# A change to a kernel

A Trainium2 kernel in Tile for eight cores. Each change is traced through the code before it is run; then its result is given, and at the end why.

## The inputs

From the reference program:

~~~python
kernel_name = 'mk_seq_postln_d1_jaxref_r4_962933'
~~~

The reference program's inputs, by name, type and shape, before any split over the cores:

~~~text
L0_attn_x: bfloat16 [1, 4096, 256]
L0_attn_Wqkv: bfloat16 [256, 768]
L0_attn_bqkv: bfloat16 [768]
L0_attn_gamma_q: bfloat16 [256]
L0_attn_beta_q: bfloat16 [256]
L0_attn_gamma_k: bfloat16 [256]
L0_attn_beta_k: bfloat16 [256]
L0_attn_Wo: bfloat16 [256, 256]
L0_attn_bo: bfloat16 [256]
L0_ffn_sg_w: bfloat16 [512, 256]
L0_ffn_su_w: bfloat16 [512, 256]
L0_ffn_sd_w: bfloat16 [256, 512]
L0_ffn_router_w: bfloat16 [8, 256]
L0_ffn_routing_bias: bfloat16 [8]
L0_ffn_wg: bfloat16 [8, 512, 256]
L0_ffn_wu: bfloat16 [8, 512, 256]
L0_ffn_wd: bfloat16 [8, 256, 512]
~~~

## The kernel

This version passes the check below. Parts that the changes do not touch are left out, as marked.

~~~python
import ml_dtypes
import numpy as np
import concourse.bass as bass
import concourse.tile as tile
from concourse import libnrt, mybir
from concourse.dve_ops import TENSOR_MUL_SAT
BF = mybir.dt.bfloat16
F32 = mybir.dt.float32
ACTF = mybir.ActivationFunctionType
OP = mybir.AluOpType
RANKS = ("core_a", "core_b", "hbm")
P = 128
NT = 4
H = 16
D = 16
G = D + 1
WSH = 384
WEX = 3072
def input_shard_spec():
    return {
        "L0_attn_x": (None, RANKS, None),
        "L0_ffn_sg_w": (RANKS, None),
        "L0_ffn_su_w": (RANKS, None),
        "L0_ffn_sd_w": (RANKS, None),
        "L0_ffn_wg": (RANKS, None, None),
        "L0_ffn_wu": (RANKS, None, None),
        "L0_ffn_wd": (RANKS, None, None),
    }
# ... lines 29 to 39 left out
    offs, parts, at = {}, [], 0
# ... lines 41 to 45 left out
def _rank_table():
    r = np.arange(8)[:, None, None]
    p = np.arange(P)[None, :, None]
    m = np.arange(P)[None, None, :]
    return ((p % 16 == m % 16) & (p // 16 < r)).astype(ml_dtypes.bfloat16).reshape(8 * P, P)
def kernel(tc: tile.TileContext, ins: dict, outs: list) -> None:
# ... lines 52 to 61 left out
    FH = mybir.dt.float16
# ... lines 63 to 86 left out
    V, S, T, GP = nc.vector, nc.scalar, nc.tensor, nc.gpsimd
    def values(eng, ap, lo_, hi_):
        _, v = nc.values_load_multi_w_load_instructions(
            ap,
            engines=[eng.engine],
            min_val=lo_,
            max_val=hi_,
            skip_runtime_bounds_check_because="a sum of 512 one-hot rows, floored where it is an extent",
        )
        return v
    ones = {}
    for eng, k in ((T, "pe"), (S, "act"), (V, "dve")):
# ... lines 99 to 105 left out
    with contextlib.ExitStack() as st:
# ... lines 107 to 109 left out
        psum = st.enter_context(tc.psum_pool(name="psum", bufs=1))
        def bank(i, shape, dt, name):
            return psum.tile(shape, dt, name=name, tag="bank%d" % i, offset=2048 * i)
        def ct(shape, dt, name):
            return cst.tile(shape, dt, name=name)
        xs = ct([P, NT, 256], BF, "xs")
        wqkv = ct([P, 2, 768], BF, "wqkv")
        C = ct([P, tab.shape[1]], BF, "C")
# ... lines 118 to 170 left out
        rbb = ct([P, 8], BF, "rbb")
# ... lines 172 to 176 left out
        iota8, blk8, tok, late = i8s[:, 0:8], i8s[:, 16:24], i8s[:, 24:28], i8s[:, 28:36]
        ios = ct([P, 288], FH, "ios")
        nc.sync.dma_start(out=ios[:], in_=io[:, :])
        io128, ifold, io32 = ios[:, 0:128], ios[:, 128:256], ios[:, 256:288]
        idf = ct([P, P], F32, "idf")
        def cc_(k):
            a, n = offs[k]
            return C[:, a : a + n]
# ... lines 185 to 213 left out
        def heat(i, n):
            wp = bank(i, [P, 512], F32, name="warmp")
            for _ in range(n):
                T.matmul(wp[:], warm[:, 0:P], warm[:], start=True, stop=True, skip_group_check=True)
# ... lines 218 to 239 left out
        def root(i):
            S.activation(rs[:, i], mv[:, i, :, 1], ACTF.Sqrt, scale=256.0 / 255.0)
        def rstd(i):
            V.tensor_scalar(rs[:, i], rs[:, i], 1e-6, None, OP.add)
            V.reciprocal(rs[:, i], rs[:, i])
        def bstat(i, tb):
            V.bn_stats(bs[:, i, tb, :], src[i, tb])
        def baggr(i, tb):
            V.bn_aggr(mv[:, i, tb, :], bs[:, i, tb, :])
        def normed(i, tb):
            if i == 1 and tb < 3:
                S.activation(
                    xn[:, i, tb, :], src[i, tb], ACTF.Identity, bias=nm[:, tb : tb + 1], scale=rs[:, i, tb : tb + 1]
                )
            else:
                V.tensor_scalar(
                    xn[:, i, tb, :], src[i, tb], mv[:, i, tb, 0:1], rs[:, i, tb : tb + 1], OP.subtract, OP.mult
                )
        def flip(i, b):
            tp = bank(b, [P, 2, 512], BF, name="tpn")
            for tb in range(NT):
                for hf in range(2):
                    T.transpose(tp[:, hf, tb * P : (tb + 1) * P], xn[:, i, tb, hf * P : (hf + 1) * P], ident)
            return tp
        def square(i, hf, tp):
            S.activation(
                (qF, kT)[i][:, hf, :],
                tp[:, hf, :],
                ACTF.Square,
                bias=gcf[:, i, 1, hf : hf + 1],
                scale=gcf[:, i, 0, hf : hf + 1],
            )
        def parity(hf):
            for pr in range(2):
                V.tensor_scalar(qT[:, pr, hf, :], qF[:, hf, :], pq[:, pr : pr + 1], None, OP.mult)
# ... lines 275 to 281 left out
        inc_w = []
        def wflip(n, b):
            wtps[n] = bank(b, [P, 512], BF, name="wtp")
            for i, s in enumerate(pieces[n][1]):
                T.transpose(wtps[n][:, i * P : (i + 1) * P], s, ident)
        def wout(n, on_act=True):
            base = pieces[n][0]
            (S.copy if on_act else V.tensor_copy)(wmine[:, base : base + 512], wtps[n][:])
        def wsend(n):
            a, b = n * 1024, (n + 1) * 1024
            inc_w.append(
                cc.remote_dma_broadcast_einops(
                    wall[:, :, a:b], wmine[:, a:b], remote_sem=sem_w[n], repeat="R p f -> S p R f"
                )
            )
        def proj_kv(tb):
            ts = slice(tb * P, (tb + 1) * P)
            kv = bank(tb, [P, 512], F32, name="kv")
            kvs.append(kv)
            src[1, tb] = kv[:, 0:256]
            T.matmul(kv[:], xT[:, 0, ts], wqkv[:, 0, 256:768], start=True, stop=False)
            T.matmul(kv[:], xT[:, 1, ts], wqkv[:, 1, 256:768], start=False, stop=False)
            T.matmul(kv[:], cc_("row0"), bq[:, 256:768], start=False, stop=True)
        def proj_q(tb):
            ts = slice(tb * P, (tb + 1) * P)
            qp = bank(4 + tb, [P, 256], F32, name="qp")
            src[0, tb] = qp[:]
            T.matmul(qp[:], cc_("row0"), bq[:, 0:256], start=True, stop=False)
            T.matmul(qp[:], xT[:, 0, ts], wqkv[:, 0, 0:256], start=False, stop=False)
            T.matmul(qp[:], xT[:, 1, ts], wqkv[:, 1, 0:256], start=False, stop=True)
        def values_out(tb):
            S.copy(vaug[:, tb, :, 0:D], kvs[tb][:, 256:512].rearrange("p (h g) -> p h g", h=H))
        for tb in range(NT):
            proj_kv(tb)
        for tb in range(NT):
            proj_q(tb)
        for tb in range(NT):
# ... lines 319 to 323 left out
        rstd(1)
        V.scalar_tensor_tensor(nm[:], mv[:, 1, :, 0], -1.0, rs[:, 1], OP.mult, OP.mult)
        for tb in range(1, NT):
            bstat(0, tb)
        for tb in range(NT):
# ... lines 329 to 335 left out
        for tb in range(NT):
            normed(0, tb)
        GP.tensor_copy(gcf[:], gc[:])
        heat(0, 3)
        tk = flip(1, 1)
        for hf in range(2):
            square(1, hf, tk)
        wflip(0, 3)
        wflip(1, 0)
        kbs = []
        for hf in range(2):
            kb = bank((2, 5)[hf], [P, NT, P], BF, name="kb")
            kbs.append(kb)
            for tb in range(NT):
                T.transpose(kb[:, tb, :], kT[:, hf, tb * P : (tb + 1) * P], ident)
# ... lines 351 to 355 left out
        kvm = ct([P, 2, 8 * G], BF, "kvm")
        blk2 = cc_("block").unsqueeze(1).to_broadcast([P, 2, 8 * G])
        def local_state(dst, t2, first, last):
            for hf in range(2):
                T.matmul(
                    dst[:, hf, :],
                    kn[:, t2, hf * P : (hf + 1) * P],
                    vaug[:, t2, hf * 8 : hf * 8 + 8, :],
                    start=first and hf == 0,
                    stop=last,
                    skip_group_check=True,
                )
# ... lines 368 to 381 left out
        for b in range(4):
            T.transpose(wsp[:, 256 + b * 32 : 256 + (b + 1) * 32], sdn[:, b * P : (b + 1) * P], ident[0:32, 0:32])
        wout(0, False)
        wout(1, False)
        V.tensor_tensor(kvm[:], kt[:], blk2, OP.mult)
        sp = bank(3, [P, 2 * 8 * G], F32, name="sp")
        T.matmul(sp[:], cc_("fold"), kvm[:], start=True, stop=True)
# ... lines 389 to 393 left out
        inc_h = cc.remote_dma_broadcast_einops(wsh[:], wshm[:], remote_sem=sem_h, repeat="R p f -> S p R f")
        wsend(0)
        cc.wait_inc(sem_s, inc_s, acquire=[sall[:]])
        cc.wait_inc(sem_h, inc_h, acquire=[wsh[:]])
        causal4 = cc_("causal").unsqueeze(1).to_broadcast([P, 4, P])
        pTs = [ct([P, H, P], BF, "pT%d" % i) for i in range(NT)]
        kvl = ct([P, NT, 2, 8 * G], BF, "kvl")
# ... lines 401 to 403 left out
        at = ct([P, NT, H, D], BF, "at")
# ... lines 405 to 411 left out
        ACT_TILES = ((0, 2), (0, 2, 3), (0, 1, 2), (0, 2))
        def scores(tb, pair):
            ts = slice(tb * P, (tb + 1) * P)
            js = (2 * pair, 2 * pair + 1)
            base = 2 * pair
            scs = [bank(base + j % 2, [P, 4, P], F32, name="sc") for j in js]
            for n in range(4):
                hf, pr = n // 2, n % 2
                for j, sc in zip(js, scs):
                    rows = slice(32 * j, 32 * j + 32)
                    T.matmul(sc[:, n, :], kT[rows, hf, ts], qT[rows, pr, hf, ts], start=True, stop=True)
            for j, sc in zip(js, scs):
                dst = pTs[tb][:, 4 * j : 4 * j + 4, :]
                if j in ACT_TILES[tb]:
                    S.copy(dst, sc[:])
                    GP.affine_select(dst, dst, [[0, 4], [1, P]], OP.is_ge, 0.0, base=0, channel_multiplier=-1)
                else:
                    V.tensor_tensor(dst, sc[:], causal4, OP.mult)
        pres = {}
        def earlier(tb):
            pres[tb] = bank(4 + tb, [P, 2, 8 * G], F32, name="pre")
            for t2 in range(tb):
                local_state(pres[tb], t2, t2 == 0, False)
        def prefix(tb):
            T.matmul(pres[tb][:], rm[:], sall[:], start=tb == 0, stop=True, skip_group_check=True)
        def masked(tb):
            V.tensor_tensor(kvl[:, tb], pres[tb][:], blk2, OP.mult)
        tail = {}
        def st1(tb):
            ts = slice(tb * P, (tb + 1) * P)
            o = bank(4 + tb, [P, H, G], F32, name="o")
            tail[tb] = o
            for n in range(H):
                j, hf, pr = n // 4, (n % 4) // 2, n % 2
                h = hf * 8 + 2 * j + pr
                T.matmul(o[:, h, :], pTs[tb][:, n, :], vaug[:, tb, h, :], start=n == 0, stop=False, skip_group_check=True)
            for hf in range(2):
                T.matmul(
                    o[:, hf * 8 : hf * 8 + 8, :], qF[:, hf, ts], kvl[:, tb, hf, :],
                    start=False, stop=hf == 1, skip_group_check=True,
                )
        def stz(tbs):
            for tb in tbs:
                V.tensor_scalar(z[:, tb], tail[tb][:, :, D], 1e-6, None, OP.add)
            for tb in tbs:
                V.reciprocal(z[:, tb], z[:, tb])
        def sto(tbs):
            for tb in tbs:
                V.tensor_tensor(
                    at[:, tb], tail[tb][:, :, 0:D], z[:, tb].unsqueeze(2).to_broadcast([P, H, D]), OP.mult
                )
        def st2(tb):
            tp = bank(4 + tb, [P, 256], BF, name="atp")
            for hf in range(2):
                T.transpose(tp[:, hf * P : (hf + 1) * P], at[:, tb, hf * 8 : hf * 8 + 8, :], ident)
            S.copy(aT[:, tb], tp[:].rearrange("p (h t) -> p h t", h=2))
        def st3(tb):
            r = bank(4 + tb, [P, 256], F32, name="prj")
            tail[tb] = r
            T.matmul(r[:], cc_("row0"), bo[:], start=True, stop=False)
            T.matmul(r[:], ident, xs[:, tb, :], start=False, stop=False)
            T.matmul(r[:], aT[:, tb, 0, :], wo[:, 0, :], start=False, stop=False)
            T.matmul(r[:], aT[:, tb, 1, :], wo[:, 1, :], start=False, stop=True)
        def stb(tb):
            V.bn_stats(lbs[:, tb, :], tail[tb][:])
        def sta(tb):
            V.bn_aggr(lmv[:, tb, :], lbs[:, tb, :])
        def sqrt2(p):
            S.activation(lrs[:, 2 * p : 2 * p + 2], lmv[:, 2 * p : 2 * p + 2, 1], ACTF.Sqrt, bias=eps[:])
        def rcp2(p):
            t2 = slice(2 * p, 2 * p + 2)
            V.reciprocal(lrs[:, t2], lrs[:, t2])
            if p == 0:
                V.scalar_tensor_tensor(lnm[:, t2], lmv[:, t2, 0], -1.0, lrs[:, t2], OP.mult, OP.mult)
        def st4(tb, on_act):
            r = tail[tb]
            if on_act:
                S.activation(
                    x1[:, tb, :], r[:], ACTF.Identity, bias=lnm[:, tb : tb + 1], scale=lrs[:, tb : tb + 1]
                )
            else:
                V.tensor_scalar(
                    x1[:, tb, :], r[:], lmv[:, tb, 0:1], lrs[:, tb : tb + 1], OP.subtract, OP.mult
                )
        I32 = mybir.dt.int32
        def newton(w, tag):
            a, h, t = (ct([P, 2], F32, tag + n) for n in "aht")
            t2 = slice(2 * w, 2 * w + 2)
            var, mean, r = lmv[:, t2, 1], lmv[:, t2, 0], lrs[:, t2]
            todo = [
                lambda: V.tensor_scalar(a[:], var, 1e-5, None, OP.add),
                lambda: V.tensor_scalar(h[:], var, 1e-5, -0.5, OP.add, OP.mult),
                lambda: V.tensor_scalar(r.bitcast(I32), a[:].bitcast(I32), -0.5, float(0x5F3759DF), OP.mult, OP.add),
            ]
            for _ in range(2):
                todo += [
                    lambda: V.tensor_tensor(t[:], r, r, OP.mult),
                    lambda: V.tensor_tensor(t[:], t[:], h[:], OP.mult),
                    lambda: V.scalar_tensor_tensor(r, t[:], 1.5, r, OP.add, OP.mult),
                ]
            todo.append(lambda: V.scalar_tensor_tensor(lnm[:, t2], mean, -1.0, r, OP.mult, OP.mult))
            return todo
        def st5(tb):
            ts = slice(tb * P, (tb + 1) * P)
            tp = bank(4 + tb, [P, 2, P], F32, name="xtp")
            for hf in range(2):
                T.transpose(tp[:, hf, :], x1[:, tb, hf * P : (hf + 1) * P], idf[:])
            hv = hi[:, ts, :].rearrange("p t h -> p h t")
            S.copy(hv, tp[:])
            tail[tb] = tp
        def stl(tb):
            ts = slice(tb * P, (tb + 1) * P)
            hv = hi[:, ts, :].rearrange("p t h -> p h t")
            V.tensor_tensor(lo[:, ts, :].rearrange("p t h -> p h t"), tail[tb][:], hv, OP.subtract)
        def st6(tb):
            ts = slice(tb * P, (tb + 1) * P)
            for n, (s_, hf) in enumerate([(hi, 0), (hi, 1), (lo, 0), (lo, 1)]):
                T.matmul(lgs[tb // 2][:, tb % 2, :], s_[:, ts, hf], rwT[:, hf, :], start=n == 0, stop=n == 3)
        U32 = mybir.dt.uint32
        lgs = [None, None]
        rtp = bank(2, [P, 16], BF, name="rtp")
        for hf in range(2):
            T.transpose(rtp[:, hf * 8 : hf * 8 + 8], rwn[:, hf * P : (hf + 1) * P], ident[0:8, 0:8])
        S.copy(rwT[:], rtp[:].rearrange("p (h e) -> p h e", h=2))
        earlier(0)
        earlier(1)
        scores(0, 0)
        scores(0, 1)
        wflip(2, 6)
        wflip(3, 7)
        prefix(0)
        prefix(1)
        masked(0)
        masked(1)
        scores(1, 0)
        scores(1, 1)
        wout(2)
        wout(3)
        wsend(1)
        scores(2, 0)
        st1(0)
        st1(1)
        stz((0, 1))
        sto((0, 1))
        scores(2, 1)
        for tb in (2, 3):
            earlier(tb)
        for tb in (2, 3):
            prefix(tb)
        st2(0)
        st2(1)
        masked(2)
        masked(3)
        scores(3, 0)
        scores(3, 1)
        st3(0)
        st3(1)
        wflip(4, 0)
        wflip(5, 1)
        wout(4)
        stb(0)
        stb(1)
        sta(0)
        sta(1)
        sqrt2(0)
        rcp2(0)
        S.activation(dummy[:], lrs[:, 0:1], ACTF.Silu)
        st4(0, False)
        st4(1, False)
        st1(2)
        st5(0)
        st5(1)
        stl(0)
        stl(1)
        st1(3)
        wout(5)
        wsend(2)
        lgs[0] = bank(0, [P, 2, 8], F32, name="lg")
        st6(0)
        st6(1)
        stz((2, 3))
        wsg = ct([P, 2, 2, 8, 64], BF, "wsg")
        for hf in range(2):
            for which in range(2):
                a = hf * P + which * 64
                GP.tensor_copy(wsg[:, which, hf], wsh[:, :, a : a + 64])
        hTs = pTs[0].rearrange("p (b n) t -> p b (n t)", b=4)
        ssl = pTs[1].rearrange("p (b n) t -> p b (n t)", b=4)
        def shared_up(w, b, k):
            t2 = slice(256 * w, 256 * w + 256)
            ps = bank(k, [P, 2, 256], F32, name="sgu_ps")
            for which in range(2):
                for hf in range(2):
                    T.matmul(
                        ps[:, which, :], wsg[:, which, hf, 2 * b : 2 * b + 2, :], hi[:, t2, hf],
                        start=hf == 0, stop=hf == 1, skip_group_check=True,
                    )
            S.activation(ssl[:, b, t2], ps[:, 0, :], ACTF.Silu)
            return lambda: V.tensor_tensor(hTs[:, b, t2], ps[:, 1, :], ssl[:, b, t2], OP.mult)
        hi32 = hi[:].rearrange("p t h -> p (t h)").bitcast(U32)
        yT32 = [t[:, 0:514, :].rearrange("p t h -> p (t h)").bitcast(U32) for t in yTs]
        R = [{}, {}]
        BANKS = ({"rk": 1, "wp": 2, "ip": 3, "iq": 0, "cp": 5}, {"rk": 5, "wp": 5, "ip": 5, "iq": 5, "cp": 6})
        wB = ct([P, NT, 2, P, 2], BF, "wB")
        i8b = iota8.unsqueeze(1).unsqueeze(1).to_broadcast([P, 2, 2, 8])
        for w in range(2):
            for n, sh, dt in (
                ("pb", [P, 2, 8], F32),
                ("ps", [P, 2, 8], F32),
                ("mx", [P, 2, 8], F32),
                ("mi", [P, 2, 8], U32),
                ("mif", [P, 2, 2], F32),
                ("oh", [P, 2, 2, 8], BF),
                ("ohs", [P, 2, 8], BF),
                ("ogt", [P, 2, 2, 8], BF),
                ("m16", [P, 4], F32),
                ("R2", [P, 2, 8], F32),
                ("pt", [P, 2, 2, 8], F32),
                ("pos", [P, 4], F32),
                ("cnt", [1, 8], mybir.dt.uint16),
                ("offi", [1, 8], mybir.dt.uint16),
                ("sm", [P, 2], F32),
                ("fi", [P, 4], I32),
                ("fl", [P, 4], F32),
                ("kr", [P, 4], F32),
                ("off", [P, 8], F32),
                ("w2", [P, 2, 2], BF),
                ("key", [P, 4], F32),
                ("B", [P, 4, 16], FH),
                ("A", [P, 4, P], FH),
                ("iw", [P, 8, 16], FH),
                ("idx", [P, 129], mybir.dt.uint16),
                ("R3", [P, 2, 8], F32),
                ("pc", [P, 4], F32),
                ("dd", [P, 2, 2, 8], FH),
                ("cidx", [P, 33], mybir.dt.uint16),
            ):
                R[w][n] = ct(sh, dt, n + str(w))
            GP.memset(R[w]["idx"][:, 128:129], 0)
            GP.memset(R[w]["cidx"][:, 32:33], 0)
        def choose(w):
            r = R[w]
            pb, ps, mx, mi, mif = (r[n] for n in ("pb", "ps", "mx", "mi", "mif"))
            V.scalar_tensor_tensor(
                pb[:], lgs[w][:], 1e-30, rbb[:].unsqueeze(1).to_broadcast([P, 2, 8]), OP.add, OP.add
            )
            S.activation(ps[:], pb[:], ACTF.Silu)
            V.reciprocal(pb[:], pb[:])
            V.tensor_tensor(ps[:], ps[:], pb[:], OP.mult)
            for b in range(2):
                V.max(mx[:, b, :], ps[:, b, :])
            for b in range(2):
                V.max_index(mi[:, b, :], mx[:, b, :], ps[:, b, :])
            V.tensor_copy(mif[:], mi[:, :, 0:2].rearrange("p b c -> p c b"))
            mib = mif[:].unsqueeze(3).to_broadcast([P, 2, 2, 8])
            V.tensor_tensor(r["oh"][:], i8b, mib, OP.is_equal)
            V.tensor_tensor(r["ohs"][:], r["oh"][:, 0], r["oh"][:, 1], OP.add)
            V.tensor_tensor(r["ogt"][:], i8b, mib, OP.is_gt)
            V.tensor_scalar(r["m16"][:], mif[:].rearrange("p c b -> p (c b)"), 16.0, None, OP.mult)
        def ranks(w):
            r = R[w]
            rk = bank(BANKS[w]["rk"], [P, 4, 8], F32, name="rk")
            r["rk"] = rk
            T.matmul(rk[:, 0:2, :], cc_("strict"), r["ohs"][:], start=True, stop=False, skip_group_check=True)
            for b in range(2):
                T.matmul(
                    rk[:, b + 1 : 3, :],
                    cc_("ones"),
                    r["ohs"][:, b, :].unsqueeze(1).to_broadcast([P, 2 - b, 8]),
                    start=False, stop=False, skip_group_check=True,
                )
            for i in range(4):
                T.matmul(
                    rk[:, 3, :], cc_("ones"), r["ogt"][:, i // 2, i % 2, :],
                    start=False, stop=i == 3, skip_group_check=True,
                )
        def keys(w):
            r = R[w]
            rk, oh, mx = r["rk"], r["oh"], r["mx"]
            V.tensor_tensor(r["pt"][:], oh[:], rk[:, 0:2, :].unsqueeze(1).to_broadcast([P, 2, 2, 8]), OP.mult)
            V.tensor_copy(r["R2"][:], rk[:, 0:2, :])
            V.tensor_reduce(r["pos"][:], r["pt"][:], axis=mybir.AxisListType.X, op=OP.add)
            V.tensor_scalar(r["cnt"][:], rk[0:1, 2, :], 1.0, None, OP.max)
            V.tensor_tensor(r["sm"][:], mx[:, :, 0], mx[:, :, 1], OP.add)
            V.tensor_scalar(r["fi"][:], r["pos"][:], 1.0 / 16.0, -0.46875, OP.mult, OP.add)
            V.tensor_tensor(r["kr"][:], r["pos"][:], r["m16"][:], OP.add)
            V.reciprocal(r["sm"][:], r["sm"][:])
            V.tensor_copy(r["fl"][:], r["fi"][:])
            V.tensor_tensor(r["off"][:], rk[:, 3, :], late, OP.add)
            V.tensor_tensor(
                r["w2"][:], mx[:, :, 0:2].rearrange("p b c -> p c b"),
                r["sm"][:].unsqueeze(1).to_broadcast([P, 2, 2]), OP.mult,
            )
            V.scalar_tensor_tensor(r["key"][:], r["fl"][:], -16.0, r["kr"][:], OP.mult, OP.add)
            V.tensor_copy(r["offi"][:], r["off"][0:1, :])
            A, B = r["A"], r["B"]
            V.tensor_tensor(
                B[:], io32[:, 0:16].unsqueeze(1).to_broadcast([P, 4, 16]),
                r["fl"][:].unsqueeze(2).to_broadcast([P, 4, 16]), OP.is_equal,
            )
            GP.tensor_scalar(A[:, 3, :], io128, r["key"][:, 3:4], None, OP.is_equal)
            for i in range(3):
                V.tensor_scalar(A[:, i, :], io128, r["key"][:, i : i + 1], None, OP.is_equal)
                if i == 0:
                    bv = B[:].rearrange("p (c b) r -> p c b r", c=2)
                    V.tensor_tensor(
                        bv, bv, tok[:, 0:2].unsqueeze(1).unsqueeze(3).to_broadcast([P, 2, 2, 16]), OP.mult
                    )
        def weight_rows(w):
            r = R[w]
            wp = bank(BANKS[w]["wp"], [P, 512], F32, name="wp")
            for i in range(4):
                T.matmul(
                    wp[:, i * P : (i + 1) * P], r["w2"][:, i // 2, i % 2 : i % 2 + 1].to_broadcast([P, P]), ident,
                    start=True, stop=True,
                )
            r["wrow"] = wk.tile([P, 512], BF, name="wrow")
            S.copy(r["wrow"][:], wp[:])
        def weights_wide(w):
            for c in range(2):
                GP.tensor_copy(
                    wB[:, 2 * w : 2 * w + 2, c],
                    R[w]["wrow"][:, c * 256 : c * 256 + 256]
                    .rearrange("p (b t) -> p b t", b=2)
                    .unsqueeze(3)
                    .to_broadcast([P, 2, P, 2]),
                )
        def slots(w):
            r = R[w]
            ip = bank(BANKS[w]["ip"], [P, 16], F32, name="ip")
            for i in range(4):
                T.matmul(ip[:], r["A"][:, i, :], r["B"][:, i, :], start=i == 0, stop=i == 3)
            V.tensor_tensor(
                r["iw"][:], ip[:].unsqueeze(1).to_broadcast([P, 8, 16]),
                blk8.unsqueeze(2).to_broadcast([P, 8, 16]), OP.mult,
            )
        def slot_index(w):
            r = R[w]
            iq = bank(BANKS[w]["iq"], [P, 128], F32, name="iq")
            T.matmul(iq[:], ifold, r["iw"][:], start=True, stop=True)
            V.tensor_copy(r["idx"][:, 0:128], iq[:])
        def combine_rows(w):
            r = R[w]
            V.tensor_tensor(r["R3"][:], r["R2"][:], r["off"][:].unsqueeze(1).to_broadcast([P, 2, 8]), OP.add)
            V.tensor_tensor(
                r["pt"][:], r["oh"][:], r["R3"][:].unsqueeze(1).to_broadcast([P, 2, 2, 8]), OP.mult
            )
            V.tensor_reduce(r["pc"][:], r["pt"][:], axis=mybir.AxisListType.X, op=OP.add)
            V.tensor_tensor(
                r["dd"][:],
                blk8.unsqueeze(1).unsqueeze(1).to_broadcast([P, 2, 2, 8]),
                r["pc"][:].rearrange("p (c b) -> p b c", c=2).unsqueeze(3).to_broadcast([P, 2, 2, 8]),
                OP.mult,
            )
        def combine_index(w):
            cp = bank(BANKS[w]["cp"], [P, 32], F32, name="cp")
            T.matmul(cp[:], ifold, R[w]["dd"][:], start=True, stop=True)
            V.tensor_copy(R[w]["cidx"][:, 0:32], cp[:])
        order = [1, 2, 3, 4, 5, 6, 7, 0]
        entries = [(w, e) for w in range(2) for e in order]
        xes = {}
        def dispatch(w, e):
            xe = xep.tile([P, 258, 2], BF, name="xe")
            GP.indirect_copy(
                xe[:].rearrange("p t h -> p (t h)").bitcast(U32),
                hi32[:, 256 * w : 256 * w + 256],
                R[w]["idx"][:, e * 16 : e * 16 + 17],
                True,
            )
            xes[w, e] = xe
        regs = {}
        def extents(eng, k, w):
            ns = values(eng, R[w]["cnt"][0:1, :], 1, 256)
            o1, o2, half = ones[k]
            unit = (o1, o1)
            for e in range(0, 8, 2):
                i = 16 * w + 2 * e
                if k == "pe":
                    shapes = [[(s_, n), unit, unit, unit] for n in ns[e : e + 2] for s_ in (o1, o2)]
                    each = 2
                elif k == "act":
                    shapes = [
                        f for n in ns[e : e + 2] for f in ([(o1, n), (half, o2), unit, unit], [(o2, n), (o1, o2), unit, unit])
                    ]
                    each = 2
                else:
                    shapes = [[(o1, n), unit, unit, unit] for n in ns[e : e + 2]]
                    each = 1
                r = [eng.shape_register(i + j) for j in range(2 * each)]
                eng.move_shape(r, shapes)
                regs[k, w, e], regs[k, w, e + 1] = r[0:each], r[each:]
        offr = [None, None]
        choose(0)
        ranks(0)
        sto((2, 3))
        st2(2)
        st2(3)
        keys(0)
        st3(2)
        stb(2)
        slots(0)
        slot_index(0)
        st3(3)
        extents(T, "pe", 0)
        extents(S, "act", 0)
        for e in order:
            dispatch(0, e)
        stb(3)
        sta(2)
        sta(3)
        extents(V, "dve", 0)
        weight_rows(0)
        for i in range(3):
            cc.wait_inc(sem_w[i], inc_w[i], acquire=[wall[:, :, i * 1024 : (i + 1) * 1024]])
        offr[0] = values(GP, R[0]["offi"][0:1, :], 0, 514)
        turn = [0]
        drip = newton(1, "n1")
        def up(w, e):
            xe = xes[w, e]
            p1, p2 = regs["pe", w, e]
            a1 = regs["act", w, e][0]
            v1 = regs["dve", w, e][0]
            hT = wk.tile([P, 4, 256], BF, name="hT", bufs=3)
            for b2 in range(2):
                k = turn[0] % (2 if w == 0 else 3)
                turn[0] += 1
                gu = [bank(2 * k + which, [P, 2, 256], F32, name="gu") for which in range(2)]
                for which in range(2):
                    for i in range(2):
                        for hf in range(2):
                            a = which * 1024 + hf * 512 + (2 * b2 + i) * P
                            T.matmul(
                                gu[which][:, i, :].shape_from_register(p1),
                                wall[:, e, a : a + P],
                                xe[:, 0:256, hf].shape_from_register(p2),
                                start=hf == 0,
                                stop=hf == 1,
                                skip_group_check=True,
                            )
                sl = wk.tile([P, 2, 256], BF, name="sl", bufs=4)
                S.activation(sl[:].shape_from_register(a1), gu[0][:].shape_from_register(a1), ACTF.Silu)
                for i in range(2):
                    V.custom_op(
                        TENSOR_MUL_SAT,
                        out=hT[:, 2 * b2 + i, :].shape_from_register(v1),
                        in0=gu[1][:, i, :].shape_from_register(v1),
                        in1=sl[:, i, :].shape_from_register(v1),
                        s0=3.3895e38,
                        s1=-3.3895e38,
                    )
                    for f in drip[0:2]:
                        f()
                    del drip[0:2]
            return hT
        def down(n):
            w, e = entries[n]
            hT = hts[n]
            p1, p2 = regs["pe", w, e]
            y = bank(7 if n == 15 else 4 if n < 7 else 6, [P, 2, 256], F32, name="y")
            for hf in range(2):
                for b in range(4):
                    a = 2048 + b * 256 + hf * P
                    T.matmul(
                        y[:, hf, :].shape_from_register(p1),
                        wall[:, e, a : a + P],
                        hT[:, b, :].shape_from_register(p1),
                        start=b == 0,
                        stop=b == 3,
                        skip_group_check=True,
                    )
            dst = yS[n % 4] if e else yTs[w][:, 0:256, :]
            a1, a2 = regs["act", w, e]
            S.activation(
                dst[:].rearrange("p t h -> p h t").shape_from_register(a2), y[:].shape_from_register(a1), ACTF.Copy
            )
            if e:
                GP.tensor_copy(
                    yTs[w][:].rearrange("p t h -> p (t h)").bitcast(U32)[:, bass.ds(offr[w][e], 256)],
                    yS[n % 4].rearrange("p t h -> p (t h)").bitcast(U32),
                )
        raccs = {}
        def base(tb, acc, first):
            raccs[tb] = acc
            ts = slice(tb * P, (tb + 1) * P)
            for b in range(4):
                T.matmul(
                    acc, hTs[:, b, ts], wsh[:, :, 256 + b * 32 : 288 + b * 32],
                    start=first and b == 0, stop=False, skip_group_check=True,
                )
            for s_ in (hi, lo):
                for hf in range(2):
                    T.matmul(
                        acc[:, hf * P : (hf + 1) * P], s_[:, ts, hf], ident,
                        start=False, stop=False, skip_group_check=True,
                    )
        ygs = []
        def collect(w):
            yg = wk.tile([P, 516, 2], BF, name="yg")
            ygs.append(yg)
            GP.indirect_copy(
                yg[:].rearrange("p t h -> p (t h)").bitcast(U32), yT32[w], R[w]["cidx"][:], True
            )
        def weigh(w, j):
            yv = ygs[w][:, j * 256 : (j + 1) * 256]
            V.tensor_tensor(yv, yv, wB[:, 2 * w + j].rearrange("p c t h -> p (c t) h"), OP.mult)
        def gathered(w, j):
            tb = 2 * w + j
            for c in range(2):
                for hf in range(2):
                    T.matmul(
                        raccs[tb][:, hf * P : (hf + 1) * P],
                        ygs[w][:, j * 256 + c * P : j * 256 + (c + 1) * P, hf],
                        ident,
                        start=False, stop=c == 1 and hf == 1, skip_group_check=True,
                    )
        def moments(w):
            for j in range(2):
                V.bn_stats(lbs[:, 2 * w + j, :], raccs[2 * w + j])
            for j in range(2):
                V.bn_aggr(lmv[:, 2 * w + j, :], lbs[:, 2 * w + j, :])
        def early_normal(tb):
            S.activation(
                ymine[:, tb, :], raccs[tb], ACTF.Identity, bias=lnm[:, tb : tb + 1], scale=lrs[:, tb : tb + 1]
            )
        def normal(w):
            t2 = slice(2 * w, 2 * w + 2)
            V.scalar_tensor_tensor(lnm[:, t2], lmv[:, t2, 0], -1.0, lrs[:, t2], OP.mult, OP.mult)
            for j in range(2):
                tb = 2 * w + j
                if j == 1:
                    S.activation(
                        ymine[:, tb, :], raccs[tb], ACTF.Identity, bias=lnm[:, tb : tb + 1], scale=lrs[:, tb : tb + 1]
                    )
                else:
                    V.tensor_scalar(
                        ymine[:, tb, :], raccs[tb], lmv[:, tb, 0:1], lrs[:, tb : tb + 1], OP.subtract, OP.mult
                    )
        ov = out[0].rearrange("(r b p) c -> p r b c", r=8, p=P)
        hts = {}
        for n in range(16):
            hts[n] = up(*entries[n])
            if n == 1:
                for f in drip:
                    f()
                drip.clear()
                st4(2, True)
                st4(3, True)
            if n == 2:
                st5(2)
                st5(3)
                stl(2)
                stl(3)
            if n == 3:
                lgs[1] = bank(5, [P, 2, 8], F32, name="lg")
                st6(2)
                st6(3)
                choose(1)
            if n == 4:
                ranks(1)
                keys(1)
            if n == 5:
                slots(1)
                slot_index(1)
                for e in order[0:4]:
                    dispatch(1, e)
            if n >= 2:
                down(n - 2)
            if n == 6:
                mul = [shared_up(0, b, 6 + b % 2) for b in range(2)]
                weight_rows(1)
                for f in mul:
                    f()
                combine_rows(0)
                for e in order[4:6]:
                    dispatch(1, e)
            if n == 7:
                extents(S, "act", 1)
                extents(T, "pe", 1)
                extents(V, "dve", 1)
                for e in order[6:]:
                    dispatch(1, e)
                weights_wide(0)
                offr[1] = values(GP, R[1]["offi"][0:1, :], 0, 514)
                mul = [shared_up(0, b, 6 + b % 2) for b in range(2, 4)]
                for f in mul:
                    f()
            if n == 8:
                combine_index(0)
            if n == 9:
                collect(0)
                acc0 = bank(7, [P, 2, 256], F32, name="racc")
                base(0, acc0[:, 0, :], True)
                base(1, acc0[:, 1, :], False)
            if 10 <= n < 14:
                k = turn[0] % 3
                turn[0] += 1
                shared_up(1, n - 10, 2 * k)()
            if n == 10:
                combine_rows(1)
            if n == 11:
                weigh(0, 0)
                weigh(0, 1)
            if n == 12:
                gathered(0, 0)
                gathered(0, 1)
                moments(0)
                combine_index(1)
                drip += newton(0, "n2")
                weights_wide(1)
            if n == 14:
                early_normal(0)
                early_normal(1)
        base(2, bank(4, [P, 256], F32, name="racc")[:], True)
# ... lines 1025 to 1029 left out
        for tb in range(2):
            nc.sync.dma_start(out=ov[:, :, tb, :], in_=y0all[:, :, tb * 256 : (tb + 1) * 256])
        base(3, bank(5, [P, 256], F32, name="racc")[:], True)
        down(15)
        S.activation(dummy[:], yTs[1][:, 0, 0:1], ACTF.Sqrt, scale=0.0)
        collect(1)
        for j in range(2):
            weigh(1, j)
            gathered(1, j)
        moments(1)
        S.activation(lrs[:, 2:4], lmv[:, 2:4, 1], ACTF.Sqrt, bias=eps[:])
        V.reciprocal(lrs[:, 2:4], lrs[:, 2:4])
        normal(1)
        for arm in tc.SwitchCoreId([mybir.EngineType.Pool, mybir.EngineType.SP], n=128):
            me = arm.logical % 8
            dst = libnrt.logical_to_physical_core_id(arm.logical - me, arm.node_id_4) % 128
            to = libnrt.PhysicalAddress.from_phys(dst, node_id=arm.node_id_4)
            mask, left = 0, libnrt.get_dma_mask_from_physical(int(arm) % 128, dst)
            for _ in range(8):
                mask |= left & -left
                left &= left - 1
            for j in range(2 if me else 0):
                cc.remote_dma(
                    yall[:, me, j, :],
# ... lines 1054 to 1065 left out
~~~

## The check

Each version is built for the chip and then run in the instruction-level simulator with its race detector on. The run must end, and the outputs must be finite and agree with the reference within bounds. A version can fail by a data race, a semaphore race, a deadlock, NaN or inf, wrong values, a read of memory that it has not written, or a refusal by the build. The simulator fills memory that was never written with NaN and refuses most reads of bytes that still belong to an earlier tile. Tile gives a tile its slot at its first write; tiles of one tag take their slots in the order in which the code first writes them, while other ready work may be reordered; a deadlock over slots is found when the kernel is built.

## Change 1, to the kernel above

~~~diff
--- before.py
+++ after.py
@@ -541,23 +541,23 @@
         wflip(3, 7)
         prefix(0)
         prefix(1)
+        wout(2)
         masked(0)
         masked(1)
         scores(1, 0)
         scores(1, 1)
-        wout(2)
         wout(3)
         wsend(1)
+        earlier(2)
+        prefix(2)
         scores(2, 0)
         st1(0)
         st1(1)
         stz((0, 1))
         sto((0, 1))
         scores(2, 1)
-        for tb in (2, 3):
-            earlier(tb)
-        for tb in (2, 3):
-            prefix(tb)
+        earlier(3)
+        prefix(3)
         st2(0)
         st2(1)
         masked(2)
@@ -566,30 +566,31 @@
         scores(3, 1)
         st3(0)
         st3(1)
-        wflip(4, 0)
-        wflip(5, 1)
-        wout(4)
         stb(0)
         stb(1)
         sta(0)
         sta(1)
         sqrt2(0)
+        st1(2)
+        st1(3)
+        wflip(4, 0)
+        wflip(5, 1)
         rcp2(0)
         S.activation(dummy[:], lrs[:, 0:1], ACTF.Silu)
         st4(0, False)
         st4(1, False)
-        st1(2)
         st5(0)
         st5(1)
+        wout(4)
+        wout(5)
+        wsend(2)
+        stz((2, 3))
         stl(0)
         stl(1)
-        st1(3)
-        wout(5)
-        wsend(2)
+        sto((2, 3))
         lgs[0] = bank(0, [P, 2, 8], F32, name="lg")
         st6(0)
         st6(1)
-        stz((2, 3))
         wsg = ct([P, 2, 2, 8, 64], BF, "wsg")
         for hf in range(2):
             for which in range(2):
@@ -611,7 +612,7 @@
         hi32 = hi[:].rearrange("p t h -> p (t h)").bitcast(U32)
         yT32 = [t[:, 0:514, :].rearrange("p t h -> p (t h)").bitcast(U32) for t in yTs]
         R = [{}, {}]
-        BANKS = ({"rk": 1, "wp": 2, "ip": 3, "iq": 0, "cp": 5}, {"rk": 5, "wp": 5, "ip": 5, "iq": 5, "cp": 6})
+        BANKS = ({"rk": 1, "wp": 2, "ip": 3, "iq": 0, "cp": 5}, {"rk": 5, "wp": 5, "ip": 7, "iq": 7, "cp": 6})
         wB = ct([P, NT, 2, P, 2], BF, "wB")
         i8b = iota8.unsqueeze(1).unsqueeze(1).to_broadcast([P, 2, 2, 8])
         for w in range(2):
@@ -649,25 +650,30 @@
                 R[w][n] = ct(sh, dt, n + str(w))
             GP.memset(R[w]["idx"][:, 128:129], 0)
             GP.memset(R[w]["cidx"][:, 32:33], 0)
+        def choose_head(w):
+            r = R[w]
+            V.scalar_tensor_tensor(
+                r["pb"][:], lgs[w][:], 1e-30, rbb[:].unsqueeze(1).to_broadcast([P, 2, 8]), OP.add, OP.add
+            )
+            S.activation(r["ps"][:], r["pb"][:], ACTF.Silu)
         def choose(w):
             r = R[w]
             pb, ps, mx, mi, mif = (r[n] for n in ("pb", "ps", "mx", "mi", "mif"))
-            V.scalar_tensor_tensor(
-                pb[:], lgs[w][:], 1e-30, rbb[:].unsqueeze(1).to_broadcast([P, 2, 8]), OP.add, OP.add
-            )
-            S.activation(ps[:], pb[:], ACTF.Silu)
-            V.reciprocal(pb[:], pb[:])
-            V.tensor_tensor(ps[:], ps[:], pb[:], OP.mult)
-            for b in range(2):
-                V.max(mx[:, b, :], ps[:, b, :])
-            for b in range(2):
-                V.max_index(mi[:, b, :], mx[:, b, :], ps[:, b, :])
-            V.tensor_copy(mif[:], mi[:, :, 0:2].rearrange("p b c -> p c b"))
             mib = mif[:].unsqueeze(3).to_broadcast([P, 2, 2, 8])
-            V.tensor_tensor(r["oh"][:], i8b, mib, OP.is_equal)
-            V.tensor_tensor(r["ohs"][:], r["oh"][:, 0], r["oh"][:, 1], OP.add)
-            V.tensor_tensor(r["ogt"][:], i8b, mib, OP.is_gt)
-            V.tensor_scalar(r["m16"][:], mif[:].rearrange("p c b -> p (c b)"), 16.0, None, OP.mult)
+            todo = [
+                lambda: V.reciprocal(pb[:], pb[:]),
+                lambda: V.tensor_tensor(ps[:], ps[:], pb[:], OP.mult),
+            ]
+            todo += [lambda b=b: V.max(mx[:, b, :], ps[:, b, :]) for b in range(2)]
+            todo += [lambda b=b: V.max_index(mi[:, b, :], mx[:, b, :], ps[:, b, :]) for b in range(2)]
+            todo += [
+                lambda: V.tensor_copy(mif[:], mi[:, :, 0:2].rearrange("p b c -> p c b")),
+                lambda: V.tensor_tensor(r["oh"][:], i8b, mib, OP.is_equal),
+                lambda: V.tensor_tensor(r["ogt"][:], i8b, mib, OP.is_gt),
+                lambda: V.tensor_tensor(r["ohs"][:], r["oh"][:, 0], r["oh"][:, 1], OP.add),
+                lambda: V.tensor_scalar(r["m16"][:], mif[:].rearrange("p c b -> p (c b)"), 16.0, None, OP.mult),
+            ]
+            return todo
         def ranks(w):
             r = R[w]
             rk = bank(BANKS[w]["rk"], [P, 4, 8], F32, name="rk")
@@ -687,36 +693,57 @@
                 )
         def keys(w):
             r = R[w]
-            rk, oh, mx = r["rk"], r["oh"], r["mx"]
-            V.tensor_tensor(r["pt"][:], oh[:], rk[:, 0:2, :].unsqueeze(1).to_broadcast([P, 2, 2, 8]), OP.mult)
-            V.tensor_copy(r["R2"][:], rk[:, 0:2, :])
-            V.tensor_reduce(r["pos"][:], r["pt"][:], axis=mybir.AxisListType.X, op=OP.add)
-            V.tensor_scalar(r["cnt"][:], rk[0:1, 2, :], 1.0, None, OP.max)
-            V.tensor_tensor(r["sm"][:], mx[:, :, 0], mx[:, :, 1], OP.add)
-            V.tensor_scalar(r["fi"][:], r["pos"][:], 1.0 / 16.0, -0.46875, OP.mult, OP.add)
-            V.tensor_tensor(r["kr"][:], r["pos"][:], r["m16"][:], OP.add)
-            V.reciprocal(r["sm"][:], r["sm"][:])
-            V.tensor_copy(r["fl"][:], r["fi"][:])
-            V.tensor_tensor(r["off"][:], rk[:, 3, :], late, OP.add)
-            V.tensor_tensor(
-                r["w2"][:], mx[:, :, 0:2].rearrange("p b c -> p c b"),
-                r["sm"][:].unsqueeze(1).to_broadcast([P, 2, 2]), OP.mult,
-            )
-            V.scalar_tensor_tensor(r["key"][:], r["fl"][:], -16.0, r["kr"][:], OP.mult, OP.add)
-            V.tensor_copy(r["offi"][:], r["off"][0:1, :])
+            oh = r["oh"]
             A, B = r["A"], r["B"]
-            V.tensor_tensor(
-                B[:], io32[:, 0:16].unsqueeze(1).to_broadcast([P, 4, 16]),
-                r["fl"][:].unsqueeze(2).to_broadcast([P, 4, 16]), OP.is_equal,
-            )
-            GP.tensor_scalar(A[:, 3, :], io128, r["key"][:, 3:4], None, OP.is_equal)
-            for i in range(3):
-                V.tensor_scalar(A[:, i, :], io128, r["key"][:, i : i + 1], None, OP.is_equal)
-                if i == 0:
-                    bv = B[:].rearrange("p (c b) r -> p c b r", c=2)
-                    V.tensor_tensor(
-                        bv, bv, tok[:, 0:2].unsqueeze(1).unsqueeze(3).to_broadcast([P, 2, 2, 16]), OP.mult
-                    )
+            bv = B[:].rearrange("p (c b) r -> p c b r", c=2)
+            def a_col(eng, i):
+                eng.tensor_scalar(A[:, i, :], io128, r["key"][:, i : i + 1], None, OP.is_equal)
+            def key():
+                V.scalar_tensor_tensor(r["key"][:], r["fl"][:], -16.0, r["kr"][:], OP.mult, OP.add)
+                a_col(GP, 3)
+            return [
+                lambda: V.tensor_tensor(
+                    r["pt"][:], oh[:], r["rk"][:, 0:2, :].unsqueeze(1).to_broadcast([P, 2, 2, 8]), OP.mult
+                ),
+                lambda: V.tensor_reduce(r["pos"][:], r["pt"][:], axis=mybir.AxisListType.X, op=OP.add),
+                lambda: V.tensor_scalar(r["fi"][:], r["pos"][:], 1.0 / 16.0, -0.46875, OP.mult, OP.add),
+                lambda: V.tensor_tensor(r["kr"][:], r["pos"][:], r["m16"][:], OP.add),
+                lambda: V.tensor_copy(r["fl"][:], r["fi"][:]),
+                key,
+                lambda: V.tensor_tensor(
+                    B[:], io32[:, 0:16].unsqueeze(1).to_broadcast([P, 4, 16]),
+                    r["fl"][:].unsqueeze(2).to_broadcast([P, 4, 16]), OP.is_equal,
+                ),
+                lambda: a_col(V, 0),
+                lambda: V.tensor_tensor(
+                    bv, bv, tok[:, 0:2].unsqueeze(1).unsqueeze(3).to_broadcast([P, 2, 2, 16]), OP.mult
+                ),
+                lambda: a_col(V, 1),
+                lambda: a_col(V, 2),
+            ]
+        def extras(w):
+            r = R[w]
+            mx = r["mx"]
+            return [
+                lambda: V.tensor_scalar(r["cnt"][:], r["rk"][0:1, 2, :], 1.0, None, OP.max),
+                lambda: V.tensor_tensor(r["off"][:], r["rk"][:, 3, :], late, OP.add),
+                lambda: V.tensor_copy(r["offi"][:], r["off"][0:1, :]),
+                lambda: V.tensor_copy(r["R2"][:], r["rk"][:, 0:2, :]),
+                lambda: V.tensor_tensor(r["sm"][:], mx[:, :, 0], mx[:, :, 1], OP.add),
+                lambda: V.reciprocal(r["sm"][:], r["sm"][:]),
+                lambda: V.tensor_tensor(
+                    r["w2"][:], mx[:, :, 0:2].rearrange("p b c -> p c b"),
+                    r["sm"][:].unsqueeze(1).to_broadcast([P, 2, 2]), OP.mult,
+                ),
+            ]
+        def run(*lists):
+            for f in [f for l in lists for f in l]:
+                f()
+        def weave(a, b):
+            while a or b:
+                for l in (a, b):
+                    if l:
+                        l.pop(0)()
         def weight_rows(w):
             r = R[w]
             wp = bank(BANKS[w]["wp"], [P, 512], F32, name="wp")
@@ -752,17 +779,21 @@
             V.tensor_copy(r["idx"][:, 0:128], iq[:])
         def combine_rows(w):
             r = R[w]
-            V.tensor_tensor(r["R3"][:], r["R2"][:], r["off"][:].unsqueeze(1).to_broadcast([P, 2, 8]), OP.add)
-            V.tensor_tensor(
-                r["pt"][:], r["oh"][:], r["R3"][:].unsqueeze(1).to_broadcast([P, 2, 2, 8]), OP.mult
-            )
-            V.tensor_reduce(r["pc"][:], r["pt"][:], axis=mybir.AxisListType.X, op=OP.add)
-            V.tensor_tensor(
-                r["dd"][:],
-                blk8.unsqueeze(1).unsqueeze(1).to_broadcast([P, 2, 2, 8]),
-                r["pc"][:].rearrange("p (c b) -> p b c", c=2).unsqueeze(3).to_broadcast([P, 2, 2, 8]),
-                OP.mult,
-            )
+            return [
+                lambda: V.tensor_tensor(
+                    r["R3"][:], r["R2"][:], r["off"][:].unsqueeze(1).to_broadcast([P, 2, 8]), OP.add
+                ),
+                lambda: V.tensor_tensor(
+                    r["pt"][:], r["oh"][:], r["R3"][:].unsqueeze(1).to_broadcast([P, 2, 2, 8]), OP.mult
+                ),
+                lambda: V.tensor_reduce(r["pc"][:], r["pt"][:], axis=mybir.AxisListType.X, op=OP.add),
+                lambda: V.tensor_tensor(
+                    r["dd"][:],
+                    blk8.unsqueeze(1).unsqueeze(1).to_broadcast([P, 2, 2, 8]),
+                    r["pc"][:].rearrange("p (c b) -> p b c", c=2).unsqueeze(3).to_broadcast([P, 2, 2, 8]),
+                    OP.mult,
+                ),
+            ]
         def combine_index(w):
             cp = bank(BANKS[w]["cp"], [P, 32], F32, name="cp")
             T.matmul(cp[:], ifold, R[w]["dd"][:], start=True, stop=True)
@@ -801,31 +832,40 @@
                 eng.move_shape(r, shapes)
                 regs[k, w, e], regs[k, w, e + 1] = r[0:each], r[each:]
         offr = [None, None]
-        choose(0)
-        ranks(0)
-        sto((2, 3))
+        choose_head(0)
         st2(2)
         st2(3)
-        keys(0)
+        run(choose(0))
+        ranks(0)
         st3(2)
+        st3(3)
         stb(2)
-        slots(0)
-        slot_index(0)
-        st3(3)
-        extents(T, "pe", 0)
-        extents(S, "act", 0)
-        for e in order:
-            dispatch(0, e)
+        k0 = keys(0)
+        run(k0[0:2])
         stb(3)
         sta(2)
         sta(3)
+        n1 = newton(1, "n1")
+        weave(k0[2:], n1)
+        slots(0)
+        slot_index(0)
+        for e in order:
+            dispatch(0, e)
+        run(extras(0))
+        extents(T, "pe", 0)
+        st4(2, True)
+        st4(3, True)
+        st5(2)
+        st5(3)
+        extents(S, "act", 0)
+        stl(2)
+        stl(3)
         extents(V, "dve", 0)
-        weight_rows(0)
         for i in range(3):
             cc.wait_inc(sem_w[i], inc_w[i], acquire=[wall[:, :, i * 1024 : (i + 1) * 1024]])
         offr[0] = values(GP, R[0]["offi"][0:1, :], 0, 514)
         turn = [0]
-        drip = newton(1, "n1")
+        drip = []
         def up(w, e):
             xe = xes[w, e]
             p1, p2 = regs["pe", w, e]
@@ -867,7 +907,7 @@
             w, e = entries[n]
             hT = hts[n]
             p1, p2 = regs["pe", w, e]
-            y = bank(7 if n == 15 else 4 if n < 7 else 6, [P, 2, 256], F32, name="y")
+            y = bank(7 if n == 15 else 4 if n < 8 else 6, [P, 2, 256], F32, name="y")
             for hf in range(2):
                 for b in range(4):
                     a = 2048 + b * 256 + hf * P
@@ -950,54 +990,55 @@
         hts = {}
         for n in range(16):
             hts[n] = up(*entries[n])
-            if n == 1:
-                for f in drip:
-                    f()
-                drip.clear()
-                st4(2, True)
-                st4(3, True)
-            if n == 2:
-                st5(2)
-                st5(3)
-                stl(2)
-                stl(3)
-            if n == 3:
+            if n == 0:
                 lgs[1] = bank(5, [P, 2, 8], F32, name="lg")
                 st6(2)
                 st6(3)
-                choose(1)
+                choose_head(1)
+                drip += choose(1)
+            if n == 1:
+                weight_rows(0)
+            if n == 2:
+                run(drip)
+                drip.clear()
+                ranks(1)
+                drip += keys(1)
             if n == 4:
-                ranks(1)
-                keys(1)
+                run(drip)
+                drip.clear()
+                slots(1)
+                drip += extras(1)
             if n == 5:
-                slots(1)
                 slot_index(1)
-                for e in order[0:4]:
+                for e in order[0:3]:
                     dispatch(1, e)
             if n >= 2:
                 down(n - 2)
+            if n == 5:
+                run(drip)
+                drip.clear()
+                drip += combine_rows(0)
             if n == 6:
-                mul = [shared_up(0, b, 6 + b % 2) for b in range(2)]
+                for e in order[3:5]:
+                    dispatch(1, e)
                 weight_rows(1)
-                for f in mul:
-                    f()
-                combine_rows(0)
-                for e in order[4:6]:
-                    dispatch(1, e)
-            if n == 7:
                 extents(S, "act", 1)
                 extents(T, "pe", 1)
+            if n == 7:
+                run(drip)
+                drip.clear()
                 extents(V, "dve", 1)
-                for e in order[6:]:
+                for e in order[5:]:
                     dispatch(1, e)
                 weights_wide(0)
                 offr[1] = values(GP, R[1]["offi"][0:1, :], 0, 514)
-                mul = [shared_up(0, b, 6 + b % 2) for b in range(2, 4)]
-                for f in mul:
-                    f()
+            if 5 <= n < 9:
+                drip.append(shared_up(0, n - 5, 6 + n % 2))
             if n == 8:
                 combine_index(0)
             if n == 9:
+                run(drip)
+                drip.clear()
                 collect(0)
                 acc0 = bank(7, [P, 2, 256], F32, name="racc")
                 base(0, acc0[:, 0, :], True)
@@ -1007,7 +1048,7 @@
                 turn[0] += 1
                 shared_up(1, n - 10, 2 * k)()
             if n == 10:
-                combine_rows(1)
+                drip += combine_rows(1)
             if n == 11:
                 weigh(0, 0)
                 weigh(0, 1)
~~~

### Trace

1. Hunks in order.
- Hunk 1: `wout(2)` moves before `masked(0)`. `earlier(2)`/`prefix(2)` (bank 6) move before `scores(2, 0)`. `earlier(3)`/`prefix(3)` (bank 7) stay after `scores(2, 1)`.
- Hunk 2: `st1(2)`, `st1(3)` (banks 6, 7) and `wflip(4, 0)`, `wflip(5, 1)` (banks 0, 1) now follow `sqrt2(0)`. `wout(4)`, `wout(5)`, `wsend(2)` follow `st5(1)`. `stz`/`sto((2, 3))` come before `lgs[0]`.
- Hunk 3: BANKS[1] `ip`, `iq` go from 5 to 7.
- Hunk 4: `choose` splits into `choose_head` and a list.
- Hunk 5: `keys` becomes a list; `extras`, `run`, `weave` are new.
- Hunk 6: `combine_rows` returns a list.
- Hunk 7: the pre-loop sequence is reordered; `newton(1)`, `st4`, `st5`, `stl` for 2 and 3 move before the loop; `weight_rows(0)` leaves it.
- Hunk 8: `y` uses bank 4 for n < 8.
- Hunk 9: the loop schedule changes; lists go through `drip`; `shared_up(0, ·)` runs at n = 5..8 in banks 7, 6, 7, 6.
- Hunk 10: `combine_rows(1)` goes into `drip`.

2. Banks 6 and 7 in hunk 1. Could `earlier(2)` wait for ever on `wtps[2]`? Bank 6 holds `wflip(2, 6)`, whose only reader is `wout(2)` on ScalarE. That reader is now written before `scores(1, 0)`, so it needs only transposes already ahead on TensorE. `pres[2]` follows it. Bank 7: `wflip(3, 7)`, then `wout(3)`, then `earlier(3)`. No reader of an older tile comes after the newer tile's writer.
The first matmul of `local_state` starts with `first and hf == 0`, and the second half-group relies on cleared bits. By the Trainium skill's PSUM page a first matmul clears its whole bank over the written quadrants, so hf = 1 overwrites and later ones add. `prefix(2)` uses `start=tb == 0`, false. The sum stays right.

3. Does `st1(0)` in bank 4 collide with `pres[0]`? `masked(0)` reads it before `st1(0)`. Bank 4 then runs o, atp, prj, xtp. The readers `sto((0, 1))`, the `S.copy` of `st2(0)`, `stb(0)`/`st4(0)` and `stl(0)` each come before the next writer or are the last.

4. Hunk 2. `st1(2)` writes bank 6 after `masked(2)` read `pres[2]`, and needs `pTs[2]` and `kvl[:, 2]`, both written earlier. `tail[2]`, `tail[3]` become o tiles; `st4(0)`, `st5(0)`, `stl(0)` use only keys 0 and 1. `stz((2, 3))` and `sto((2, 3))` read banks 6 and 7 before `st2(2)` writes the next tile there.
Banks 0 and 1: sc of `scores(3, 0)`, then wtp 4 and 5, read by `wout(4)`, `wout(5)`; then `lgs[0]` in bank 0 and `rk` in bank 1. `wsend(2)` follows both `wout` calls, and `inc_w` is still appended 0, 1, 2, as `sem_w[i], inc_w[i]` require.

5. The lambdas. Does any bind a loop variable late? `V.max` and `V.max_index` use `b=b`; `a_col` takes i as argument with literals 0, 1, 2. `r["rk"]` is looked up when run; `ranks(w)` sets it first. `choose` holds pb, ps, mx, mi, mif of its own w. `weave(k0[2:], n1)` alternates and drains both.
Chain for w = 0: pt, pos (run after `stb(2)`), fi, kr, fl, key, then A[3] on GP after key is written, B, A[0], bv, A[1], A[2]. `kr` needs m16, the last item of `choose(0)`, run earlier. Each read has an earlier write, and GP touches only SBUF.

6. Pre-loop data. `choose_head(0)` reads `lgs[0]` after `st6(0)`, `st6(1)`. `slots(0)` writes bank 3 after the `scores(3, 1)` readers; `slot_index(0)` writes bank 0 after `choose_head(0)` read `lgs[0]`. `extras(0)` writes cnt, offi, w2 before `extents(T, "pe", 0)` and `values(GP, ...offi)`.
`newton(1)` needs lmv 2 and 3: `sta(2)`, `sta(3)` stand just before. `st4(2, True)` reads lnm and lrs after the weave. `st5(2)` writes bank 6 after `st4(2)` read prj there. `dispatch(0, e)` reads tokens 0..255 of `hi32`, while `st5(2)` and `st5(3)` write 256..511.

7. Is `st6(2)` at n = 0 reading unwritten lo? `stl(2)`, `stl(3)` are now before the loop. `lgs[1]` takes bank 5 after `stl(1)` read xtp there.

8. `drip` counts: two per i, four i per `up`, so 8 per trip. n = 0 queues `choose(1)`: 2+2+2+5 = 11. `up(1)` runs 8, `up(2)` runs 3, then `ranks(1)` reads ohs and ogt. It queues `keys(1)`, 11: `up(3)` 8, `up(4)` 3, then `slots(1)`. It queues `extras(1)`, 7, all run in `up(5)`. n = 5 queues `combine_rows(0)`, 4, and one shared product, 5 in all, run in `up(6)`. `newton(0)` at n = 12 has 3+6+1 = 10: 8 in `up(13)`, 2 in `up(14)`, before `early_normal(0)` at n = 14.

9. Bank 5 and the change to 7. `rk` of w = 1 is live from n = 2 to `up(5)`, because `extras(1)` reads it late. `ip` at n = 4 in bank 5 would stand behind `extras`; it is now in 7, free after `stl(3)`. `iq` at n = 5 in bank 7 follows the `iw` read of ip. `wp` of w = 1 takes bank 5 at n = 6, after `extras(1)`. `cp` of w = 0 at n = 8 follows gu of `up(8)`.

10. Shared products held over a trip. `shared_up(0, 0, 7)` at n = 5 follows the `idx` copy out of iq. Its product is read in `up(6)`. Bank 6 at n = 6 (after `stl(2)`), read in `up(7)`; bank 7 at n = 7, read in `up(8)`; bank 6 at n = 8, read in `up(9)`. `acc0` takes bank 7 at n = 9, after the n = 7 product. `down(8)` takes bank 6 at n = 10, after the n = 8 product; that is what `n < 8` buys, since `down(7)` at n = 9 is now in bank 4. `base(0, ...)` at n = 9 reads all four b of hTs; the last was run in `up(9)`.

11. Bank 4 against gu for w = 1. Turn is 16 at n = 8: k = 1, then 2, so banks 2, 3, 4, 5. `y` of `down(5)` (written at n = 7) is copied out before gu takes bank 4; gu is read in `up(8)`; `down(6)` follows. `up(9)` has turns 18, 19: banks 0..3. `down(7)` in bank 4 has no rival. `up(10)` (turns 20, 21) has k = 2 first, after the `down(7)` copy.

12. `weight_rows(0)` at n = 1, bank 2: after gu of `up(1)`, before `up(2)`; `wrow` is written before `weights_wide(0)` at n = 7. The bufs of wk and xep are in lines left out. The order of wrow tiles and of `weights_wide(0)` relative to `weight_rows(1)` is unchanged. Dispatches of w = 1 total 3, 5, 8 after n = 5, 6, 7, against 4, 6, 8 before, so never more slots at any trip.

13. Registers for w = 1. cnt is ready in `up(5)`; `extents` at n = 6 and 7 precede `up(8)`. offi is ready before `values` at n = 7. `combine_rows(1)`, queued at n = 10, runs in `up(11)`, before `combine_index(1)` at n = 12. `combine_index(0)` at n = 8 follows dd in `up(6)`; `collect(0)` follows `down(7)`.

14. Arithmetic is the same operations on the same data, so values should not move. The riskiest new access is the shared product read one trip late in banks 6 and 7; `y = bank(7 if n == 15 else 4 if n < 8 else 6, ...)` and the `up(n + 1)` drain close it. No fault was met; the forecast is a pass, with the unseen pool sizes as the remainder.

Verdict before the run: it passes the check (chance of passing: 83 in 100).

### Result

The version passed the check.

## Why change 1 passed

A near version deadlocked:

~~~text
concourse.bass_interp.DeadlockException: Deadlock detected!
Tile ip_1172 (needed by I-1173, InstMatmult from kernel.py::770) is waiting for a slot of tag 'bank5' of pool 'psum' (bufs=1); all of that tag's slots are held by rk_1072.
If the tiles on a line above must be live at the same time, raise bufs= for their tag or give some of them another tag.
If tiles on the same bytes must be live at the same time, give one of them other bytes, for example with offset= or a larger ring window.
Core 0, ins I-1174, InstMatmult from kernel.py::770 deadlocked waiting for instruction I-1173, InstMatmult from kernel.py::770 to start in instruction I-1174
[cut]
~~~

From that version to this one:

~~~diff
--- before.py
+++ after.py
@@ -613,5 +613,5 @@
         yT32 = [t[:, 0:514, :].rearrange("p t h -> p (t h)").bitcast(U32) for t in yTs]
         R = [{}, {}]
-        BANKS = ({"rk": 1, "wp": 2, "ip": 3, "iq": 0, "cp": 5}, {"rk": 5, "wp": 5, "ip": 5, "iq": 5, "cp": 6})
+        BANKS = ({"rk": 1, "wp": 2, "ip": 3, "iq": 0, "cp": 5}, {"rk": 5, "wp": 5, "ip": 7, "iq": 7, "cp": 6})
         wB = ct([P, NT, 2, P, 2], BF, "wB")
         i8b = iota8.unsqueeze(1).unsqueeze(1).to_broadcast([P, 2, 2, 8])
~~~

The weak place is PSUM bank 5 in the second half. `ranks(1)` puts `rk` there at n = 2. Its last readers moved into `extras(1)`: `cnt`, `off` and `R2` read `r["rk"]`. That list is queued at n = 4 after `slots(1)` is written, and its 7 entries run in `up(5)`. The old `keys` read all of `rk` before `slots`, which is why `"ip": 5, "iq": 5` were safe in the passing kernel.

The near version kept bank 5. Its message says `ip_1172`, needed by I-1173, waits for tag 'bank5', held by `rk_1072`. With `bufs=1`, `ip` needs `rk` released. The releasing reads come later on VectorE than the `iw` multiply, which itself needs `ip`; likely that closes the cycle, since the printed message names only the TensorE side. That a tile takes its slot at its first write comes from the check's statement, and that `rk` still held the slot comes from the message; Tile releases a tile only after every access to it.

`"ip": 7, "iq": 7` breaks it: bank 7's previous tile is the `xtp` of `st5(3)`, whose last reader `stl(3)` stands before the loop. `iq` follows the `iw` read of `ip`, and `shared_up(0, 0, 7)` follows the `idx` copy. In bank 5, `wp` comes at n = 6, after `extras(1)`.

On a chip. No chip run of this version is shown, and a pass in the simulator leaves that open.

The trace in hindsight. The forecast was right. Step 9 decided it: it saw that `extras(1)` reads `rk` late and that `ip` in bank 5 "would stand behind `extras`", which the near run confirms.

Step 10 is false where it says "that is what `n < 8` buys": the n = 8 product is drained in `up(9)`, and `hts[n] = up(*entries[n])` precedes `down(n - 2)`, so `down(7)` in bank 6 would follow that read too (not run). Step 14 repeats it by naming the `y` line as closing the risk; the `up(n + 1)` drain alone does.

Step 12 left the `wk` and `xep` pool sizes open; the pass settles them, since the kernel was built.

To carry over. When reads of a PSUM tile are deferred into a list run later, check for every tile written next under the same one-buffer tag whether its first write, or work depending on it on the reader's engine, stands before those deferred reads.
